# First layer moved to plain fp32 on a full-batch pairs buffer, with the Tensor, Scalar and Vector schedules re-interleaved

A Trainium2 kernel in raw Bass, reviewed for correctness before it was run.

## The reference

~~~python
import numpy as np
import jax
import jax.numpy as jnp
def _softmax(x, axis=-1):
    return jax.nn.softmax(x, axis=axis)
def _gelu(x):
    return jax.nn.gelu(x, approximate=True)
def _silu(x):
    return jax.nn.silu(x)
def _sigmoid(x):
    return jax.nn.sigmoid(x)
def _layernorm(x, axis=-1, eps=1e-05):
    m = jnp.mean(x, axis=axis, keepdims=True)
    v = jnp.var(x, axis=axis, keepdims=True)
    return (x - m) / jnp.sqrt(v + eps)
def _scatter_add(tgt, idx, src, axis=0):
    return tgt.at[idx].add(src)
def _segment_sum(src, seg, n):
    return jax.ops.segment_sum(src, seg, n)
kernel_name = 'mk_dlrm_tower_d1_rec_r8_c52220'
def setup_inputs(seed: int=0):
    np.random.seed(seed)
    _w = jnp.asarray
    def _rec_inputs():
        import jax
        import jax.numpy as jnp
        _tk = jax.random.key(seed)
        ids = jnp.stack([jax.random.randint(jax.random.fold_in(_tk, 200 + f), (512,), 0, v, jnp.int32) for f, v in enumerate([1000, 1000, 1250, 125000, 12500, 12500, 1000, 1000, 12500, 12500, 12500, 12500, 12500, 1250, 12500, 1250, 12500, 1250, 1000, 1000, 1000, 1000, 1000, 1000, 1000, 1000])], axis=1)
        tbl_0 = 0.05 * jax.random.normal(jax.random.fold_in(_tk, 500 + 0), (1000, 128), jnp.float32)
        tbl_1 = 0.05 * jax.random.normal(jax.random.fold_in(_tk, 500 + 1), (1000, 128), jnp.float32)
        tbl_2 = 0.05 * jax.random.normal(jax.random.fold_in(_tk, 500 + 2), (1250, 128), jnp.float32)
        tbl_3 = 0.05 * jax.random.normal(jax.random.fold_in(_tk, 500 + 3), (125000, 128), jnp.float32)
        tbl_4 = 0.05 * jax.random.normal(jax.random.fold_in(_tk, 500 + 4), (12500, 128), jnp.float32)
        tbl_5 = 0.05 * jax.random.normal(jax.random.fold_in(_tk, 500 + 5), (12500, 128), jnp.float32)
        tbl_6 = 0.05 * jax.random.normal(jax.random.fold_in(_tk, 500 + 6), (1000, 128), jnp.float32)
        tbl_7 = 0.05 * jax.random.normal(jax.random.fold_in(_tk, 500 + 7), (1000, 128), jnp.float32)
        tbl_8 = 0.05 * jax.random.normal(jax.random.fold_in(_tk, 500 + 8), (12500, 128), jnp.float32)
        tbl_9 = 0.05 * jax.random.normal(jax.random.fold_in(_tk, 500 + 9), (12500, 128), jnp.float32)
        tbl_10 = 0.05 * jax.random.normal(jax.random.fold_in(_tk, 500 + 10), (12500, 128), jnp.float32)
        tbl_11 = 0.05 * jax.random.normal(jax.random.fold_in(_tk, 500 + 11), (12500, 128), jnp.float32)
        tbl_12 = 0.05 * jax.random.normal(jax.random.fold_in(_tk, 500 + 12), (12500, 128), jnp.float32)
        tbl_13 = 0.05 * jax.random.normal(jax.random.fold_in(_tk, 500 + 13), (1250, 128), jnp.float32)
        tbl_14 = 0.05 * jax.random.normal(jax.random.fold_in(_tk, 500 + 14), (12500, 128), jnp.float32)
        tbl_15 = 0.05 * jax.random.normal(jax.random.fold_in(_tk, 500 + 15), (1250, 128), jnp.float32)
        tbl_16 = 0.05 * jax.random.normal(jax.random.fold_in(_tk, 500 + 16), (12500, 128), jnp.float32)
        tbl_17 = 0.05 * jax.random.normal(jax.random.fold_in(_tk, 500 + 17), (1250, 128), jnp.float32)
        tbl_18 = 0.05 * jax.random.normal(jax.random.fold_in(_tk, 500 + 18), (1000, 128), jnp.float32)
        tbl_19 = 0.05 * jax.random.normal(jax.random.fold_in(_tk, 500 + 19), (1000, 128), jnp.float32)
        tbl_20 = 0.05 * jax.random.normal(jax.random.fold_in(_tk, 500 + 20), (1000, 128), jnp.float32)
        tbl_21 = 0.05 * jax.random.normal(jax.random.fold_in(_tk, 500 + 21), (1000, 128), jnp.float32)
        tbl_22 = 0.05 * jax.random.normal(jax.random.fold_in(_tk, 500 + 22), (1000, 128), jnp.float32)
        tbl_23 = 0.05 * jax.random.normal(jax.random.fold_in(_tk, 500 + 23), (1000, 128), jnp.float32)
        tbl_24 = 0.05 * jax.random.normal(jax.random.fold_in(_tk, 500 + 24), (1000, 128), jnp.float32)
        tbl_25 = 0.05 * jax.random.normal(jax.random.fold_in(_tk, 500 + 25), (1000, 128), jnp.float32)
        _rk = jax.random.fold_in(_tk, 7)
        r_dense_proj = -0.000520686 + 1.00062 * jax.random.normal(jax.random.fold_in(_rk, 101), (512, 128), jnp.float32)
        W_top1 = 0.0405887 * jax.random.normal(jax.random.fold_in(_tk, 801), (607, 512), jnp.float32)
        W_top2 = 0.0441942 * jax.random.normal(jax.random.fold_in(_tk, 802), (512, 256), jnp.float32)
        W_top3 = 0.0625 * jax.random.normal(jax.random.fold_in(_tk, 803), (256, 1), jnp.float32)
        b_top1 = jnp.zeros((512,), jnp.float32)
        b_top2 = jnp.zeros((256,), jnp.float32)
        return (r_dense_proj, ids, tbl_0, tbl_1, tbl_2, tbl_3, tbl_4, tbl_5, tbl_6, tbl_7, tbl_8, tbl_9, tbl_10, tbl_11, tbl_12, tbl_13, tbl_14, tbl_15, tbl_16, tbl_17, tbl_18, tbl_19, tbl_20, tbl_21, tbl_22, tbl_23, tbl_24, tbl_25, W_top1, b_top1, W_top2, b_top2, W_top3)
    r_dense_proj, ids, tbl_0, tbl_1, tbl_2, tbl_3, tbl_4, tbl_5, tbl_6, tbl_7, tbl_8, tbl_9, tbl_10, tbl_11, tbl_12, tbl_13, tbl_14, tbl_15, tbl_16, tbl_17, tbl_18, tbl_19, tbl_20, tbl_21, tbl_22, tbl_23, tbl_24, tbl_25, W_top1, b_top1, W_top2, b_top2, W_top3 = _rec_inputs()
    def _L0_rec_setup():
        import jax, jax.numpy as jnp
        import numpy as np
        key = jax.random.key(seed)
        k1, k2 = jax.random.split(key)
        B, N_SPARSE, D = (2048, 26, 128)
        dense_proj = jax.random.normal(k1, (B, D), dtype=jnp.float32)
        sparse_embs = jax.random.normal(k2, (B, N_SPARSE, D), dtype=jnp.float32)
        return {'dense_proj': dense_proj, 'sparse_embs': sparse_embs}
    _L0_rec_all = _L0_rec_setup()
    _L0_rec_in = {k: v for k, v in _L0_rec_all.items() if k in ()}
    del _L0_rec_all
    return {'r_dense_proj': r_dense_proj, 'ids': ids, 'tbl_0': tbl_0, 'tbl_1': tbl_1, 'tbl_2': tbl_2, 'tbl_3': tbl_3, 'tbl_4': tbl_4, 'tbl_5': tbl_5, 'tbl_6': tbl_6, 'tbl_7': tbl_7, 'tbl_8': tbl_8, 'tbl_9': tbl_9, 'tbl_10': tbl_10, 'tbl_11': tbl_11, 'tbl_12': tbl_12, 'tbl_13': tbl_13, 'tbl_14': tbl_14, 'tbl_15': tbl_15, 'tbl_16': tbl_16, 'tbl_17': tbl_17, 'tbl_18': tbl_18, 'tbl_19': tbl_19, 'tbl_20': tbl_20, 'tbl_21': tbl_21, 'tbl_22': tbl_22, 'tbl_23': tbl_23, 'tbl_24': tbl_24, 'tbl_25': tbl_25, 'W_top1': W_top1, 'b_top1': b_top1, 'W_top2': W_top2, 'b_top2': b_top2, 'W_top3': W_top3}
def reference(r_dense_proj, ids, tbl_0, tbl_1, tbl_2, tbl_3, tbl_4, tbl_5, tbl_6, tbl_7, tbl_8, tbl_9, tbl_10, tbl_11, tbl_12, tbl_13, tbl_14, tbl_15, tbl_16, tbl_17, tbl_18, tbl_19, tbl_20, tbl_21, tbl_22, tbl_23, tbl_24, tbl_25, W_top1, b_top1, W_top2, b_top2, W_top3):
    import jax
    import jax.numpy as jnp
    def _L0_rec_ref(dense_proj, sparse_embs):
        import jax, jax.numpy as jnp
        import numpy as np
        all_vecs = jnp.concatenate([dense_proj[:, None, :], sparse_embs], axis=1)
        n = all_vecs.shape[1]
        interactions = jnp.einsum('bnd,bmd->bnm', all_vecs, all_vecs)
        rows, cols = np.triu_indices(n, k=1)
        interact_flat = interactions[:, rows, cols]
        return jnp.concatenate([dense_proj, interact_flat], axis=1)
    e = jnp.stack([tbl_0[ids[:, 0]], tbl_1[ids[:, 1]], tbl_2[ids[:, 2]], tbl_3[ids[:, 3]], tbl_4[ids[:, 4]], tbl_5[ids[:, 5]], tbl_6[ids[:, 6]], tbl_7[ids[:, 7]], tbl_8[ids[:, 8]], tbl_9[ids[:, 9]], tbl_10[ids[:, 10]], tbl_11[ids[:, 11]], tbl_12[ids[:, 12]], tbl_13[ids[:, 13]], tbl_14[ids[:, 14]], tbl_15[ids[:, 15]], tbl_16[ids[:, 16]], tbl_17[ids[:, 17]], tbl_18[ids[:, 18]], tbl_19[ids[:, 19]], tbl_20[ids[:, 20]], tbl_21[ids[:, 21]], tbl_22[ids[:, 22]], tbl_23[ids[:, 23]], tbl_24[ids[:, 24]], tbl_25[ids[:, 25]]], axis=1)
    z = _L0_rec_ref(r_dense_proj, e)
    z = z.reshape(z.shape[0], -1)
    h = jnp.concatenate([z, r_dense_proj], axis=1)
    h = jnp.maximum(h @ W_top1 + b_top1, 0.0)
    h = jnp.maximum(h @ W_top2 + b_top2, 0.0)
    y = h @ W_top3
    return y
_drawn_inputs = setup_inputs
def setup_inputs(seed=0):
    import zlib
    import numpy as np
    out = dict(_drawn_inputs(seed))
    spreads = {'b_top1': (0.0, 0.1), 'b_top2': (0.0, 0.1)}
    factors = {}
    for name, (base, spread) in spreads.items():
        noise = np.random.default_rng([zlib.crc32(name.encode()), seed]).standard_normal(out[name].shape)
        drawn = base * np.exp(spread * noise) if base else spread * noise
        out[name] = jnp.asarray(drawn.astype(out[name].dtype))
    for name, factor in factors.items():
        out[name] = (out[name] * factor).astype(out[name].dtype)
    return out
~~~

## The kernel before

This version passed the check below.

~~~python
import concourse.bass as bass
from concourse import mybir
from contextlib import ExitStack
BATCH = 512
DIM = 128
TABLES = 26
VECS = TABLES + 1
TILE = 128
TILES = BATCH // TILE
HALF = TILE // 2
HID1 = 512
HID2 = 256
S1 = HID1 // 128
S2 = HID2 // 128
QUADS = 4
PER_QUAD = HALF // QUADS
CHUNKS = 5
DENSE = CHUNKS
PREFIX = [1, 6, 11, 16]
CUT = [5, 10, 15, 20]
SUFFIX = [22, 17, 0, 5]
PICKED = 7
PICK_ROWS = 1000
PER_PART = 8
PICK_PARTS = PICK_ROWS // PER_PART
PIECE = PER_PART // 2
GATHERED = TABLES - PICKED
GROUPS = [(f, min(4, GATHERED - f)) for f in range(0, GATHERED, 4)]
NG = len(GROUPS)
PARTS = [(0, 256), (256, 128), (384, 64), (448, 64)]
BATCHES = [(0, 256), (256, 128), (384, 128)]
PARTS_OF = [[0], [1], [2, 3]]
def build_dlrm(nc, a, y_out):
    fp32 = mybir.dt.float32
    fp32r = mybir.dt.float32r
    fp16 = mybir.dt.float16
    i32 = mybir.dt.int32
    ALU = mybir.AluOpType
    ACT = mybir.ActivationFunctionType
    ctx = ExitStack()
    with ctx:
        def sb(name, shape, dt=fp32):
            return ctx.enter_context(nc.sbuf_tensor(name, shape, dt))
        def bank(name):
            return ctx.enter_context(nc.psum_tensor(name, [128, 512], fp32))
        def sem(name):
            return ctx.enter_context(nc.semaphore(name))
        ids = sb("ids", [128, TILES, GATHERED], i32)
        rows = [sb(f"rows{i}", [128, GATHERED, DIM]) for i in range(2)]
        vecs = sb("vecs", [128, BATCH, VECS])
        dense = sb("dense", [128, BATCH])
        dense_hi = sb("dense_hi", [128, BATCH], fp32r)
        dense_lo = sb("dense_lo", [128, BATCH], fp32r)
        pairs = [sb(f"pairs{i}", [128, CHUNKS, HALF]) for i in range(2)]
        pairs_hi = sb("pairs_hi", [128, CHUNKS, BATCH], fp32r)
        pairs_lo = sb("pairs_lo", [128, CHUNKS, BATCH], fp32r)
        w1 = sb("w1", [128, CHUNKS + 1, HID1])
        w1_dense2 = sb("w1_dense2", [128, 2, HID1])
        w1_hi = sb("w1_hi", [128, CHUNKS + 1, HID1], fp32r)
        w1_lo = sb("w1_lo", [128, CHUNKS + 1, HID1], fp32r)
        w2 = sb("w2", [128, S1, HID2])
        w3 = sb("w3", [128, S2])
        b1 = sb("b1", [128, S1])
        b2 = sb("b2", [128, S2])
        identity = sb("identity", [128, 128])
        h1 = sb("h1", [128, S1, 256])
        h2 = sb("h2", [128, S2, 256])
        y = sb("y", [1, BATCH])
        first_row = sb("first_row", [PICK_PARTS, 1])
        pick_ids = [sb(f"pick_ids{i}", [PICK_PARTS, BATCH], i32) for i in range(2)]
        offset = [sb(f"offset{i}", [PICK_PARTS, BATCH], fp16) for i in range(2)]
        table = [sb(f"table{i}", [PICK_PARTS, PER_PART, DIM]) for i in range(2)]
        table_hi = [sb(f"table_hi{i}", [PICK_PARTS, PER_PART, DIM], fp32r) for i in range(2)]
        table_lo = [sb(f"table_lo{i}", [PICK_PARTS, PER_PART, DIM], fp32r) for i in range(2)]
        onehot = [sb(f"onehot{i}", [PICK_PARTS, PIECE, BATCH], fp32r) for i in range(2)]
        turned = [bank(f"turned{i}") for i in range(2)]
        gram = [bank(f"gram{i}") for i in range(2)]
        shared = [bank(f"shared{i}") for i in range(2)]
        h2_sum = bank("h2_sum")
        y_sum = bank("y_sum")
        ids_in = sem("ids_in")
        first_in = sem("first_in")
        dense_in = sem("dense_in")
        w1_in = sem("w1_in")
        w1d_in = sem("w1d_in")
        w2_in = sem("w2_in")
        small_in = sem("small_in")
        pick_ids_in = [sem(f"pick_ids_in{i}") for i in range(2)]
        table_in = [sem(f"table_in{i}") for i in range(2)]
        rows_in = [[sem(f"rows_in{i}_{g}") for g in range(NG)] for i in range(2)]
        ident_zero = sem("ident_zero")
        ident_ready = sem("ident_ready")
        pairs_zero = sem("pairs_zero")
        w1_dense_ready = sem("w1_dense_ready")
        w1_hi_ready = sem("w1_hi_ready")
        w1_lo_ready = sem("w1_lo_ready")
        dense_hi_ready = sem("dense_hi_ready")
        dense_lo_ready = sem("dense_lo_ready")
        dense_placed = sem("dense_placed")
        table_hi_ready = sem("table_hi_ready")
        table_lo_ready = sem("table_lo_ready")
        offset_ready = sem("offset_ready")
        onehot_ready = sem("onehot_ready")
        piece_used = sem("piece_used")
        picked_placed = sem("picked_placed")
        turned_ready = sem("turned_ready")
        turned_placed = sem("turned_placed")
        gram_ready = sem("gram_ready")
        suffix_act = sem("suffix_act")
        suffix_dve = sem("suffix_dve")
        pairs_act = sem("pairs_act")
        pairs_dve = sem("pairs_dve")
        pairs_hi_ready = sem("pairs_hi_ready")
        pairs_lo_ready = sem("pairs_lo_ready")
        h1_sum_ready = sem("h1_sum_ready")
        h1_ready = sem("h1_ready")
        h2_sum_ready = sem("h2_sum_ready")
        h2_ready = sem("h2_ready")
        y_sum_ready = sem("y_sum_ready")
        y_ready = sem("y_ready")
        y_stored = sem("y_stored")
        block = ctx.enter_context(nc.Block())
        def load_pick_ids(eng, u):
            if u >= 2:
                eng.wait_ge(offset_ready, u - 1)
            eng.dma_start(pick_ids[u % 2][:, :], a["pick_ids"][u:u + 1, :].to_broadcast([PICK_PARTS, BATCH])
                          ).then_inc(pick_ids_in[u % 2], 16)
        def load_table(eng, u):
            if u >= 2:
                eng.wait_ge(table_hi_ready, u - 1)
                eng.wait_ge(table_lo_ready, u - 1)
            eng.dma_start(table[u % 2][:, :, :],
                          a[f"tbl_{GATHERED + u}"].rearrange("(p r) d -> p r d", r=PER_PART)
                          ).then_inc(table_in[u % 2], 16)
        @block.sync
        def _(sp):
            sp.dma_start(ids[:, :, :], a["ids"]).then_inc(ids_in, 16)
            load_table(sp, 0)
            load_table(sp, 1)
            sp.dma_start(dense[:, :], a["dense_t"]).then_inc(dense_in, 16)
            load_pick_ids(sp, 1)
            sp.dma_start(w1_dense2[:, :, :], a["w1_dense"]).then_inc(w1d_in, 16)
            sp.dma_start(b1[:, :], a["b1"]).then_inc(small_in, 16)
            sp.dma_start(b2[:, :], a["b2"]).then_inc(small_in, 16)
            sp.dma_start(w3[:, :], a["w3"]).then_inc(small_in, 16)
            sp.dma_start(w1[:, 0:CHUNKS, :], a["w1_pairs"]).then_inc(w1_in, 16)
            for u in range(2, PICKED):
                load_pick_ids(sp, u)
                load_table(sp, u)
            sp.dma_start(w2[:, :, :], a["w2"]).then_inc(w2_in, 16)
            sp.wait_ge(y_ready, len(BATCHES))
            sp.dma_start(y_out, y[:, :]).then_inc(y_stored, 16)
            sp.wait_ge(y_stored, 16)
        @block.gpsimd
        def _(pool):
            nc.gpsimd.memset(identity[:, :], 0.0).then_inc(ident_zero, 1)
            pool.wait_ge(ident_zero, 1)
            nc.gpsimd.affine_select(out=identity[:, :], in_=identity[:, :], compare_op=ALU.not_equal,
                                    fill=1.0, base=0, pattern=[[-1, 128]],
                                    channel_multiplier=1).then_inc(ident_ready, 1)
            pool.wait_ge(ids_in, 16)
            for t in range(TILES):
                for g, (f0, n) in enumerate(GROUPS):
                    if t >= 2:
                        pool.wait_ge(turned_ready, NG * (t - 2) + g + 1)
                    for f in range(f0, f0 + n):
                        pool.indirect_dma_start(
                            rows[t % 2][:, f, :], None, a[f"tbl_{f}"],
                            bass.IndirectOffsetOnAxis(ids[:, t, f:f + 1], 0)).then_inc(rows_in[t % 2][g], 16)
        @block.tensor
        def _(pe):
            def pick(u):
                if u >= 2:
                    pe.wait_ge(picked_placed, u - 1)
                for half in range(2):
                    for part in range(2):
                        if half == 0 and part == 0:
                            pe.wait_ge(table_hi_ready, u + 1)
                        if half == 0 and part == 1:
                            pe.wait_ge(table_lo_ready, u + 1)
                        side = (table_hi, table_lo)[part][u % 2]
                        for k in range(PIECE):
                            c = half * PIECE + k
                            if part == 0:
                                pe.wait_ge(onehot_ready, PER_PART * u + c + 1)
                            last = nc.tensor.matmul(shared[u % 2][:, :], side[:, c, :], onehot[half][:, k, :],
                                                    start=c == 0 and part == 0,
                                                    stop=c == PER_PART - 1 and part == 1)
                    last.then_inc(piece_used, 1)
            def turn(t, g):
                k = t * NG + g
                f0, n = GROUPS[g]
                pe.wait_ge(rows_in[t % 2][g], 16 * n * (t // 2 + 1))
                if k >= 2:
                    pe.wait_ge(turned_placed, k - 1)
                for u in range(n):
                    last = nc.tensor.transpose(turned[k % 2][:, u * 128:(u + 1) * 128],
                                               rows[t % 2][:, f0 + u, :], identity[:, :])
                last.then_inc(turned_ready, 1)
            def products(t, half):
                if half == 0:
                    pe.wait_ge(turned_placed, NG * (t + 1))
                if t == 0 and half == 0:
                    pe.wait_ge(dense_placed, 1)
                    pe.wait_ge(picked_placed, PICKED)
                if t >= 1:
                    pe.wait_ge(pairs_act, 2 * t + half - 1)
                    pe.wait_ge(pairs_dve, 2 * t + half - 1)
                for i in range(PER_QUAD):
                    for j in range(QUADS):
                        x = vecs[:, t * TILE + half * HALF + PER_QUAD * j + i, :]
                        last = nc.tensor.matmul(gram[half][32 * j:32 * j + VECS, i * VECS:(i + 1) * VECS],
                                                x, x, start=True, stop=True)
                last.then_inc(gram_ready, 1)
            def layer1(p):
                b0, n = PARTS[p]
                cols = slice(b0, b0 + n)
                for s in range(S1):
                    if s >= 2 or p == 3:
                        pe.wait_ge(h1_ready, S1 * p + s - 1)
                    o = slice(s * 128, (s + 1) * 128)
                    out = shared[s % 2][:, (s // 2) * n:(s // 2) * n + n]
                    for c in [DENSE] + list(range(CHUNKS)):
                        if p == 0 and s == 0 and c == DENSE:
                            pe.wait_ge(dense_hi_ready, 1)
                            pe.wait_ge(dense_lo_ready, 1)
                            pe.wait_ge(w1_hi_ready, CHUNKS + 1)
                            pe.wait_ge(w1_lo_ready, CHUNKS + 1)
                        if s == 0 and c == 0:
                            pe.wait_ge(pairs_hi_ready, (b0 + n) // HALF)
                            pe.wait_ge(pairs_lo_ready, (b0 + n) // HALF)
                        hi = dense_hi[:, cols] if c == DENSE else pairs_hi[:, c, cols]
                        lo = dense_lo[:, cols] if c == DENSE else pairs_lo[:, c, cols]
                        nc.tensor.matmul(out, w1_hi[:, c, o], hi, start=c == DENSE, stop=False)
                        nc.tensor.matmul(out, w1_hi[:, c, o], lo, start=False, stop=False)
                        last = nc.tensor.matmul(out, w1_lo[:, c, o], hi, start=False, stop=c == CHUNKS - 1)
                    last.then_inc(h1_sum_ready, 1)
            def later_layers(b):
                n = BATCHES[b][1]
                if b == 0:
                    pe.wait_ge(w2_in, 16)
                for o in range(S2):
                    for s in range(S1):
                        if o == 0:
                            pe.wait_ge(h1_ready, S1 * PARTS_OF[b][-1] + s + 1)
                        last = nc.tensor.matmul(h2_sum[:, o * n:(o + 1) * n],
                                                w2[:, s, o * 128:(o + 1) * 128], h1[:, s, 0:n],
                                                start=s == 0, stop=s == S1 - 1)
                last.then_inc(h2_sum_ready, 1)
                if b == 0:
                    pe.wait_ge(small_in, 48)
                pe.wait_ge(h2_ready, b + 1)
                for o in range(S2):
                    last = nc.tensor.matmul(y_sum[0:1, 0:n], w3[:, o:o + 1], h2[:, o, 0:n],
                                            start=o == 0, stop=o == S2 - 1)
                last.then_inc(y_sum_ready, 1)
            pick(0)
            pe.wait_ge(ident_ready, 1)
            pick(1)
            for g in range(NG):
                turn(0, g)
                pick(g + 2)
            turn(1, 0)
            turn(1, 1)
            products(0, 0)
            products(0, 1)
            for g in range(2, NG):
                turn(1, g)
            products(1, 0)
            products(1, 1)
            layer1(0)
            later_layers(0)
            for g in range(NG):
                turn(2, g)
            products(2, 0)
            products(2, 1)
            layer1(1)
            later_layers(1)
            for g in range(NG):
                turn(3, g)
            products(3, 0)
            products(3, 1)
            layer1(2)
            layer1(3)
            later_layers(2)
        def place_pairs(eng, copy, h, js, suffix_sem):
            def put(j, q, first, rows_n, cols_n):
                src = gram[h % 2][32 * j:32 * j + rows_n, 0:PER_QUAD * VECS].rearrange("n (i m) -> n m i", m=VECS)
                dst = pairs[h % 2][32 * q:32 * q + rows_n, CHUNKS - cols_n:CHUNKS, PER_QUAD * j:PER_QUAD * (j + 1)]
                return copy(dst, src[:, first + CHUNKS - cols_n:first + CHUNKS, :])
            for j in js:
                for q in range(QUADS):
                    last = put(j, q, SUFFIX[q], VECS, CHUNKS)
            last.then_inc(suffix_sem, 1)
            eng.wait_ge(suffix_sem, h + 1)
            for j in js:
                for q in range(QUADS):
                    last = put(j, q, PREFIX[q], CUT[q], CHUNKS)
            return last
        @block.scalar
        def _(act):
            def place_turned(t, g):
                k = t * NG + g
                f0, n = GROUPS[g]
                act.wait_ge(turned_ready, k + 1)
                nc.scalar.copy(vecs[:, t * TILE:(t + 1) * TILE, 1 + f0:1 + f0 + n].rearrange("d b n -> d n b"),
                               turned[k % 2][:, 0:n * 128].rearrange("d (n b) -> d n b", n=n)
                               ).then_inc(turned_placed, 1)
            def split_table(u):
                act.wait_ge(table_in[u % 2], 16 * (u // 2 + 1))
                if u >= 2:
                    act.wait_ge(piece_used, 2 * (u - 1))
                nc.scalar.copy(table_hi[u % 2][:, :, :], table[u % 2][:, :, :]).then_inc(table_hi_ready, 1)
            def place_picked(u):
                act.wait_ge(piece_used, 2 * (u + 1))
                nc.scalar.copy(vecs[:, :, 1 + GATHERED + u], shared[u % 2][:, :]).then_inc(picked_placed, 1)
            def act_pairs(h):
                act.wait_ge(gram_ready, h + 1)
                if h >= 2:
                    act.wait_ge(pairs_lo_ready, h - 1)
                place_pairs(act, nc.scalar.copy, h, (0, 2), suffix_act).then_inc(pairs_act, 1)
                act.wait_ge(pairs_act, h + 1)
                act.wait_ge(pairs_dve, h + 1)
                nc.scalar.copy(pairs_hi[:, :, h * HALF:(h + 1) * HALF], pairs[h % 2][:, :, :]
                               ).then_inc(pairs_hi_ready, 1)
            def relu1(b, p):
                p0, n = PARTS[p]
                at = p0 - BATCHES[b][0]
                for s in range(S1):
                    act.wait_ge(h1_sum_ready, S1 * p + s + 1)
                    nc.scalar.activation(h1[:, s, at:at + n], shared[s % 2][:, (s // 2) * n:(s // 2) * n + n],
                                         ACT.Relu, bias=b1[:, s:s + 1]).then_inc(h1_ready, 1)
            act.dma_start(first_row[:, :], a["first_row"]).then_inc(first_in, 16)
            load_pick_ids(act, 0)
            split_table(0)
            split_table(1)
            act.wait_ge(dense_in, 16)
            nc.scalar.copy(dense_hi[:, :], dense[:, :]).then_inc(dense_hi_ready, 1)
            place_picked(0)
            split_table(2)
            for u in range(1, PICKED):
                place_picked(u)
                if u + 2 < PICKED:
                    split_table(u + 2)
                if u - 1 < NG:
                    place_turned(0, u - 1)
                if u == 3:
                    act.wait_ge(w1_in, 16)
                if 3 <= u < 3 + 3:
                    for c in (2 * (u - 3), 2 * (u - 3) + 1):
                        if c == DENSE:
                            act.wait_ge(w1_dense_ready, 1)
                        nc.scalar.copy(w1_hi[:, c, :], w1[:, c, :]).then_inc(w1_hi_ready, 1)
            place_turned(1, 0)
            place_turned(1, 1)
            act.wait_ge(pairs_zero, 2)
            act_pairs(0)
            act_pairs(1)
            for g in range(2, NG):
                place_turned(1, g)
            act_pairs(2)
            act_pairs(3)
            act.wait_ge(small_in, 48)
            relu1(0, 0)
            for g in range(NG):
                place_turned(2, g)
            act_pairs(4)
            act_pairs(5)
            relu1(1, 1)
            for g in range(NG):
                place_turned(3, g)
            act_pairs(6)
            act_pairs(7)
            relu1(2, 2)
            relu1(2, 3)
        @block.vector
        def _(dve):
            def relu2(b):
                b0, n = BATCHES[b]
                dve.wait_ge(h2_sum_ready, b + 1)
                for o in range(S2):
                    last = nc.vector.tensor_scalar(h2[:, o, 0:n], h2_sum[:, o * n:(o + 1) * n],
                                                   b2[:, o:o + 1], 0.0, ALU.add, ALU.max)
                last.then_inc(h2_ready, 1)
                dve.wait_ge(y_sum_ready, b + 1)
                nc.vector.tensor_copy(y[:, b0:b0 + n], y_sum[0:1, 0:n]).then_inc(y_ready, 1)
            def dve_pairs(h):
                dve.wait_ge(gram_ready, h + 1)
                if h >= 2:
                    dve.wait_ge(pairs_hi_ready, h - 1)
                    dve.wait_ge(pairs_lo_ready, h - 1)
                place_pairs(dve, nc.vector.tensor_copy, h, (1, 3), suffix_dve).then_inc(pairs_dve, 1)
                dve.wait_ge(pairs_hi_ready, h + 1)
                cols = slice(h * HALF, (h + 1) * HALF)
                nc.vector.tensor_tensor(pairs_lo[:, :, cols], pairs[h % 2][:, :, :],
                                        pairs_hi[:, :, cols].bitcast(fp32), ALU.subtract).then_inc(pairs_lo_ready, 1)
            def compare(u, half):
                if u >= 1:
                    dve.wait_ge(piece_used, 2 * (u - 1) + half + 1)
                for k in range(PIECE):
                    nc.vector.tensor_scalar(onehot[half][:, k, :], offset[u % 2][:, :], float(half * PIECE + k),
                                            None, ALU.is_equal).then_inc(onehot_ready, 1)
            for i in range(2):
                nc.vector.memset(pairs[i][:, :, :], 0.0).then_inc(pairs_zero, 1)
            dve.wait_ge(first_in, 16)
            for u in range(PICKED):
                dve.wait_ge(pick_ids_in[u % 2], 16 * (u // 2 + 1))
                nc.vector.tensor_scalar(offset[u % 2][:, :], pick_ids[u % 2][:, :], first_row[:, 0:1], None,
                                        ALU.subtract).then_inc(offset_ready, 1)
                dve.wait_ge(offset_ready, u + 1)
                compare(u, 0)
                dve.wait_ge(table_hi_ready, u + 1)
                if u >= 2:
                    dve.wait_ge(piece_used, 2 * (u - 1))
                nc.vector.tensor_tensor(table_lo[u % 2][:, :, :], table[u % 2][:, :, :],
                                        table_hi[u % 2][:, :, :].bitcast(fp32), ALU.subtract).then_inc(table_lo_ready, 1)
                compare(u, 1)
                if u == 2:
                    dve.wait_ge(w1d_in, 16)
                    nc.vector.tensor_tensor(w1[:, DENSE, :], w1_dense2[:, 0, :], w1_dense2[:, 1, :],
                                            ALU.add).then_inc(w1_dense_ready, 1)
            dve.wait_ge(dense_hi_ready, 1)
            nc.vector.tensor_copy(vecs[:, :, 0], dense[:, :]).then_inc(dense_placed, 1)
            nc.vector.tensor_tensor(dense_lo[:, :], dense[:, :], dense_hi[:, :].bitcast(fp32),
                                    ALU.subtract).then_inc(dense_lo_ready, 1)
            dve.wait_ge(w1_in, 16)
            dve.wait_ge(w1_dense_ready, 1)
            for c in range(CHUNKS + 1):
                dve.wait_ge(w1_hi_ready, c + 1)
                nc.vector.tensor_tensor(w1_lo[:, c, :], w1[:, c, :], w1_hi[:, c, :].bitcast(fp32),
                                        ALU.subtract).then_inc(w1_lo_ready, 1)
            dve.wait_ge(pairs_zero, 2)
            dve_pairs(0)
            dve_pairs(1)
            dve_pairs(2)
            dve_pairs(3)
            dve.wait_ge(small_in, 48)
            relu2(0)
            dve_pairs(4)
            dve_pairs(5)
            relu2(1)
            dve_pairs(6)
            dve_pairs(7)
            relu2(2)
def kernel(**inputs):
    import numpy as _np
    import concourse.bacc as _bacc
    from concourse import mybir as _mybir
    from concourse.bass_utils import run_bass_kernel_spmd as _run
    x = {k: _np.asarray(v) for k, v in inputs.items()}
    W1 = x["W_top1"]
    row_of = {}
    for n in range(VECS):
        for m in range(n + 1, VECS):
            row_of[n, m] = DIM + len(row_of)
    n_pairs = len(row_of)
    w1_pairs = _np.zeros((128, CHUNKS, HID1), W1.dtype)
    for q in range(QUADS):
        for c in range(CHUNKS):
            for n in range(VECS):
                m = (PREFIX if n < CUT[q] else SUFFIX)[q] + c
                k = row_of.pop((min(n, m), max(n, m)), None)
                if k is not None:
                    w1_pairs[32 * q + n, c] = W1[k]
    assert not row_of
    ids = x["ids"]
    arrays = {
        "ids": ids[:, :GATHERED].reshape(TILES, 128, GATHERED).transpose(1, 0, 2),
        "pick_ids": ids[:, GATHERED:].T,
        "first_row": PER_PART * _np.arange(PICK_PARTS, dtype=_np.float32)[:, None],
        "dense_t": x["r_dense_proj"].T,
        "w1_dense": _np.stack([W1[:DIM], W1[DIM + n_pairs:]], axis=1),
        "w1_pairs": w1_pairs,
        "w2": x["W_top2"].reshape(S1, 128, HID2).transpose(1, 0, 2),
        "w3": x["W_top3"].reshape(S2, 128).T,
        "b1": x["b_top1"].reshape(S1, 128).T,
        "b2": x["b_top2"].reshape(S2, 128).T,
    }
    for f in range(TABLES):
        arrays[f"tbl_{f}"] = x[f"tbl_{f}"]
    nc = _bacc.Bacc("TRN2", target_bir_lowering=False, num_devices=1)
    arrays = {k: _np.ascontiguousarray(v) for k, v in arrays.items()}
    aps = {k: nc.dram_tensor(f"in_{k}", v.shape, _mybir.dt.from_np(v.dtype), kind="ExternalInput").ap()
           for k, v in arrays.items()}
    y_out = nc.dram_tensor("out_y", (BATCH, 1), _mybir.dt.float32, kind="ExternalOutput").ap()
    build_dlrm(nc, aps, y_out.rearrange("b o -> o b"))
    r = _run(nc, [{f"in_{k}": v for k, v in arrays.items()}], core_ids=[0])
    return r.results[0]["out_y"]
~~~

## The change

The change drops the fp32r hi/lo split of the first layer's operands. Layer 1 now multiplies fp32 `w1`, `w1_dense`, `dense` and `pairs` directly, which removes the split copies and subtractions on ScalarE and VectorE. `pairs` becomes one buffer over the whole batch, so no half-tile waits for an earlier half to be consumed. Transposes are threaded between products and layers so that TensorE has work while the other engines evacuate PSUM, and the last two half-tiles of pairs are placed before the second batch's later layers.

~~~diff
--- before.py
+++ after.py
@@ -14,9 +14,8 @@
 S2 = HID2 // 128
 QUADS = 4
 PER_QUAD = HALF // QUADS
 CHUNKS = 5
-DENSE = CHUNKS
 PREFIX = [1, 6, 11, 16]
 CUT = [5, 10, 15, 20]
 SUFFIX = [22, 17, 0, 5]
 PICKED = 7
@@ -26,11 +25,9 @@
 PIECE = PER_PART // 2
 GATHERED = TABLES - PICKED
 GROUPS = [(f, min(4, GATHERED - f)) for f in range(0, GATHERED, 4)]
 NG = len(GROUPS)
-PARTS = [(0, 256), (256, 128), (384, 64), (448, 64)]
 BATCHES = [(0, 256), (256, 128), (384, 128)]
-PARTS_OF = [[0], [1], [2, 3]]
 def build_dlrm(nc, a, y_out):
     fp32 = mybir.dt.float32
     fp32r = mybir.dt.float32r
     fp16 = mybir.dt.float16
@@ -48,17 +45,12 @@
         ids = sb("ids", [128, TILES, GATHERED], i32)
         rows = [sb(f"rows{i}", [128, GATHERED, DIM]) for i in range(2)]
         vecs = sb("vecs", [128, BATCH, VECS])
         dense = sb("dense", [128, BATCH])
-        dense_hi = sb("dense_hi", [128, BATCH], fp32r)
-        dense_lo = sb("dense_lo", [128, BATCH], fp32r)
-        pairs = [sb(f"pairs{i}", [128, CHUNKS, HALF]) for i in range(2)]
-        pairs_hi = sb("pairs_hi", [128, CHUNKS, BATCH], fp32r)
-        pairs_lo = sb("pairs_lo", [128, CHUNKS, BATCH], fp32r)
-        w1 = sb("w1", [128, CHUNKS + 1, HID1])
+        pairs = sb("pairs", [128, CHUNKS, BATCH])
+        w1 = sb("w1", [128, CHUNKS, HID1])
+        w1_dense = sb("w1_dense", [128, HID1])
         w1_dense2 = sb("w1_dense2", [128, 2, HID1])
-        w1_hi = sb("w1_hi", [128, CHUNKS + 1, HID1], fp32r)
-        w1_lo = sb("w1_lo", [128, CHUNKS + 1, HID1], fp32r)
         w2 = sb("w2", [128, S1, HID2])
         w3 = sb("w3", [128, S2])
         b1 = sb("b1", [128, S1])
         b2 = sb("b2", [128, S2])
@@ -91,12 +83,8 @@
         ident_zero = sem("ident_zero")
         ident_ready = sem("ident_ready")
         pairs_zero = sem("pairs_zero")
         w1_dense_ready = sem("w1_dense_ready")
-        w1_hi_ready = sem("w1_hi_ready")
-        w1_lo_ready = sem("w1_lo_ready")
-        dense_hi_ready = sem("dense_hi_ready")
-        dense_lo_ready = sem("dense_lo_ready")
         dense_placed = sem("dense_placed")
         table_hi_ready = sem("table_hi_ready")
         table_lo_ready = sem("table_lo_ready")
         offset_ready = sem("offset_ready")
@@ -109,10 +97,8 @@
         suffix_act = sem("suffix_act")
         suffix_dve = sem("suffix_dve")
         pairs_act = sem("pairs_act")
         pairs_dve = sem("pairs_dve")
-        pairs_hi_ready = sem("pairs_hi_ready")
-        pairs_lo_ready = sem("pairs_lo_ready")
         h1_sum_ready = sem("h1_sum_ready")
         h1_ready = sem("h1_ready")
         h2_sum_ready = sem("h2_sum_ready")
         h2_ready = sem("h2_ready")
@@ -135,16 +121,16 @@
         @block.sync
         def _(sp):
             sp.dma_start(ids[:, :, :], a["ids"]).then_inc(ids_in, 16)
             load_table(sp, 0)
+            load_pick_ids(sp, 1)
             load_table(sp, 1)
             sp.dma_start(dense[:, :], a["dense_t"]).then_inc(dense_in, 16)
-            load_pick_ids(sp, 1)
             sp.dma_start(w1_dense2[:, :, :], a["w1_dense"]).then_inc(w1d_in, 16)
             sp.dma_start(b1[:, :], a["b1"]).then_inc(small_in, 16)
             sp.dma_start(b2[:, :], a["b2"]).then_inc(small_in, 16)
             sp.dma_start(w3[:, :], a["w3"]).then_inc(small_in, 16)
-            sp.dma_start(w1[:, 0:CHUNKS, :], a["w1_pairs"]).then_inc(w1_in, 16)
+            sp.dma_start(w1[:, :, :], a["w1_pairs"]).then_inc(w1_in, 16)
             for u in range(2, PICKED):
                 load_pick_ids(sp, u)
                 load_table(sp, u)
             sp.dma_start(w2[:, :, :], a["w2"]).then_inc(w2_in, 16)
@@ -211,45 +197,48 @@
                         x = vecs[:, t * TILE + half * HALF + PER_QUAD * j + i, :]
                         last = nc.tensor.matmul(gram[half][32 * j:32 * j + VECS, i * VECS:(i + 1) * VECS],
                                                 x, x, start=True, stop=True)
                 last.then_inc(gram_ready, 1)
-            def layer1(p):
-                b0, n = PARTS[p]
+            def layer1(b):
+                b0, n = BATCHES[b]
                 cols = slice(b0, b0 + n)
+                if b == 0:
+                    pe.wait_ge(dense_in, 16)
+                    pe.wait_ge(w1_in, 16)
+                    pe.wait_ge(w1_dense_ready, 1)
                 for s in range(S1):
-                    if s >= 2 or p == 3:
-                        pe.wait_ge(h1_ready, S1 * p + s - 1)
+                    if s >= 2:
+                        pe.wait_ge(h1_ready, S1 * b + s - 1)
                     o = slice(s * 128, (s + 1) * 128)
                     out = shared[s % 2][:, (s // 2) * n:(s // 2) * n + n]
-                    for c in [DENSE] + list(range(CHUNKS)):
-                        if p == 0 and s == 0 and c == DENSE:
-                            pe.wait_ge(dense_hi_ready, 1)
-                            pe.wait_ge(dense_lo_ready, 1)
-                            pe.wait_ge(w1_hi_ready, CHUNKS + 1)
-                            pe.wait_ge(w1_lo_ready, CHUNKS + 1)
-                        if s == 0 and c == 0:
-                            pe.wait_ge(pairs_hi_ready, (b0 + n) // HALF)
-                            pe.wait_ge(pairs_lo_ready, (b0 + n) // HALF)
-                        hi = dense_hi[:, cols] if c == DENSE else pairs_hi[:, c, cols]
-                        lo = dense_lo[:, cols] if c == DENSE else pairs_lo[:, c, cols]
-                        nc.tensor.matmul(out, w1_hi[:, c, o], hi, start=c == DENSE, stop=False)
-                        nc.tensor.matmul(out, w1_hi[:, c, o], lo, start=False, stop=False)
-                        last = nc.tensor.matmul(out, w1_lo[:, c, o], hi, start=False, stop=c == CHUNKS - 1)
+                    nc.tensor.matmul(out, w1_dense[:, o], dense[:, cols], start=True, stop=False)
+                    if s == 0:
+                        pe.wait_ge(pairs_act, (b0 + n) // HALF)
+                        pe.wait_ge(pairs_dve, (b0 + n) // HALF)
+                    for c in range(CHUNKS):
+                        last = nc.tensor.matmul(out, w1[:, c, o], pairs[:, c, cols],
+                                                start=False, stop=c == CHUNKS - 1)
                     last.then_inc(h1_sum_ready, 1)
-            def later_layers(b):
+            def layer2(b):
                 n = BATCHES[b][1]
                 if b == 0:
                     pe.wait_ge(w2_in, 16)
+                else:
+                    pe.wait_ge(h2_ready, b)
                 for o in range(S2):
                     for s in range(S1):
                         if o == 0:
-                            pe.wait_ge(h1_ready, S1 * PARTS_OF[b][-1] + s + 1)
+                            pe.wait_ge(h1_ready, S1 * b + s + 1)
                         last = nc.tensor.matmul(h2_sum[:, o * n:(o + 1) * n],
                                                 w2[:, s, o * 128:(o + 1) * 128], h1[:, s, 0:n],
                                                 start=s == 0, stop=s == S1 - 1)
                 last.then_inc(h2_sum_ready, 1)
+            def layer3(b):
+                n = BATCHES[b][1]
                 if b == 0:
                     pe.wait_ge(small_in, 48)
+                else:
+                    pe.wait_ge(y_ready, b)
                 pe.wait_ge(h2_ready, b + 1)
                 for o in range(S2):
                     last = nc.tensor.matmul(y_sum[0:1, 0:n], w3[:, o:o + 1], h2[:, o, 0:n],
                                             start=o == 0, stop=o == S2 - 1)
@@ -259,35 +248,44 @@
             pick(1)
             for g in range(NG):
                 turn(0, g)
                 pick(g + 2)
-            turn(1, 0)
-            turn(1, 1)
+            for g in range(3):
+                turn(1, g)
             products(0, 0)
+            turn(1, 3)
             products(0, 1)
-            for g in range(2, NG):
-                turn(1, g)
+            turn(1, 4)
             products(1, 0)
             products(1, 1)
+            turn(2, 0)
+            turn(2, 1)
             layer1(0)
-            later_layers(0)
-            for g in range(NG):
-                turn(2, g)
+            turn(2, 2)
+            layer2(0)
+            turn(2, 3)
+            layer3(0)
+            turn(2, 4)
             products(2, 0)
             products(2, 1)
+            turn(3, 0)
+            turn(3, 1)
             layer1(1)
-            later_layers(1)
-            for g in range(NG):
-                turn(3, g)
+            turn(3, 2)
+            turn(3, 3)
+            turn(3, 4)
             products(3, 0)
             products(3, 1)
+            layer2(1)
+            layer3(1)
             layer1(2)
-            layer1(3)
-            later_layers(2)
+            layer2(2)
+            layer3(2)
         def place_pairs(eng, copy, h, js, suffix_sem):
             def put(j, q, first, rows_n, cols_n):
                 src = gram[h % 2][32 * j:32 * j + rows_n, 0:PER_QUAD * VECS].rearrange("n (i m) -> n m i", m=VECS)
-                dst = pairs[h % 2][32 * q:32 * q + rows_n, CHUNKS - cols_n:CHUNKS, PER_QUAD * j:PER_QUAD * (j + 1)]
+                b0 = h * HALF + PER_QUAD * j
+                dst = pairs[32 * q:32 * q + rows_n, CHUNKS - cols_n:CHUNKS, b0:b0 + PER_QUAD]
                 return copy(dst, src[:, first + CHUNKS - cols_n:first + CHUNKS, :])
             for j in js:
                 for q in range(QUADS):
                     last = put(j, q, SUFFIX[q], VECS, CHUNKS)
@@ -315,65 +313,56 @@
                 act.wait_ge(piece_used, 2 * (u + 1))
                 nc.scalar.copy(vecs[:, :, 1 + GATHERED + u], shared[u % 2][:, :]).then_inc(picked_placed, 1)
             def act_pairs(h):
                 act.wait_ge(gram_ready, h + 1)
-                if h >= 2:
-                    act.wait_ge(pairs_lo_ready, h - 1)
                 place_pairs(act, nc.scalar.copy, h, (0, 2), suffix_act).then_inc(pairs_act, 1)
-                act.wait_ge(pairs_act, h + 1)
-                act.wait_ge(pairs_dve, h + 1)
-                nc.scalar.copy(pairs_hi[:, :, h * HALF:(h + 1) * HALF], pairs[h % 2][:, :, :]
-                               ).then_inc(pairs_hi_ready, 1)
-            def relu1(b, p):
-                p0, n = PARTS[p]
-                at = p0 - BATCHES[b][0]
+            def relu1(b):
+                n = BATCHES[b][1]
                 for s in range(S1):
-                    act.wait_ge(h1_sum_ready, S1 * p + s + 1)
-                    nc.scalar.activation(h1[:, s, at:at + n], shared[s % 2][:, (s // 2) * n:(s // 2) * n + n],
+                    act.wait_ge(h1_sum_ready, S1 * b + s + 1)
+                    nc.scalar.activation(h1[:, s, 0:n], shared[s % 2][:, (s // 2) * n:(s // 2) * n + n],
                                          ACT.Relu, bias=b1[:, s:s + 1]).then_inc(h1_ready, 1)
+            load_pick_ids(act, 0)
             act.dma_start(first_row[:, :], a["first_row"]).then_inc(first_in, 16)
-            load_pick_ids(act, 0)
             split_table(0)
             split_table(1)
             act.wait_ge(dense_in, 16)
-            nc.scalar.copy(dense_hi[:, :], dense[:, :]).then_inc(dense_hi_ready, 1)
+            nc.scalar.copy(vecs[:, :, 0], dense[:, :]).then_inc(dense_placed, 1)
             place_picked(0)
             split_table(2)
             for u in range(1, PICKED):
                 place_picked(u)
                 if u + 2 < PICKED:
                     split_table(u + 2)
                 if u - 1 < NG:
                     place_turned(0, u - 1)
-                if u == 3:
-                    act.wait_ge(w1_in, 16)
-                if 3 <= u < 3 + 3:
-                    for c in (2 * (u - 3), 2 * (u - 3) + 1):
-                        if c == DENSE:
-                            act.wait_ge(w1_dense_ready, 1)
-                        nc.scalar.copy(w1_hi[:, c, :], w1[:, c, :]).then_inc(w1_hi_ready, 1)
-            place_turned(1, 0)
-            place_turned(1, 1)
-            act.wait_ge(pairs_zero, 2)
+            for g in range(3):
+                place_turned(1, g)
+            act.wait_ge(pairs_zero, 1)
             act_pairs(0)
+            place_turned(1, 3)
+            place_turned(1, 4)
             act_pairs(1)
-            for g in range(2, NG):
-                place_turned(1, g)
             act_pairs(2)
             act_pairs(3)
+            place_turned(2, 0)
+            place_turned(2, 1)
             act.wait_ge(small_in, 48)
-            relu1(0, 0)
-            for g in range(NG):
-                place_turned(2, g)
+            relu1(0)
+            place_turned(2, 2)
+            place_turned(2, 3)
+            place_turned(2, 4)
             act_pairs(4)
             act_pairs(5)
-            relu1(1, 1)
-            for g in range(NG):
-                place_turned(3, g)
+            place_turned(3, 0)
+            place_turned(3, 1)
+            relu1(1)
+            place_turned(3, 2)
+            place_turned(3, 3)
+            place_turned(3, 4)
             act_pairs(6)
             act_pairs(7)
-            relu1(2, 2)
-            relu1(2, 3)
+            relu1(2)
         @block.vector
         def _(dve):
             def relu2(b):
                 b0, n = BATCHES[b]
@@ -385,24 +374,15 @@
                 dve.wait_ge(y_sum_ready, b + 1)
                 nc.vector.tensor_copy(y[:, b0:b0 + n], y_sum[0:1, 0:n]).then_inc(y_ready, 1)
             def dve_pairs(h):
                 dve.wait_ge(gram_ready, h + 1)
-                if h >= 2:
-                    dve.wait_ge(pairs_hi_ready, h - 1)
-                    dve.wait_ge(pairs_lo_ready, h - 1)
                 place_pairs(dve, nc.vector.tensor_copy, h, (1, 3), suffix_dve).then_inc(pairs_dve, 1)
-                dve.wait_ge(pairs_hi_ready, h + 1)
-                cols = slice(h * HALF, (h + 1) * HALF)
-                nc.vector.tensor_tensor(pairs_lo[:, :, cols], pairs[h % 2][:, :, :],
-                                        pairs_hi[:, :, cols].bitcast(fp32), ALU.subtract).then_inc(pairs_lo_ready, 1)
             def compare(u, half):
                 if u >= 1:
                     dve.wait_ge(piece_used, 2 * (u - 1) + half + 1)
                 for k in range(PIECE):
                     nc.vector.tensor_scalar(onehot[half][:, k, :], offset[u % 2][:, :], float(half * PIECE + k),
                                             None, ALU.is_equal).then_inc(onehot_ready, 1)
-            for i in range(2):
-                nc.vector.memset(pairs[i][:, :, :], 0.0).then_inc(pairs_zero, 1)
             dve.wait_ge(first_in, 16)
             for u in range(PICKED):
                 dve.wait_ge(pick_ids_in[u % 2], 16 * (u // 2 + 1))
                 nc.vector.tensor_scalar(offset[u % 2][:, :], pick_ids[u % 2][:, :], first_row[:, 0:1], None,
@@ -415,33 +395,22 @@
                 nc.vector.tensor_tensor(table_lo[u % 2][:, :, :], table[u % 2][:, :, :],
                                         table_hi[u % 2][:, :, :].bitcast(fp32), ALU.subtract).then_inc(table_lo_ready, 1)
                 compare(u, 1)
                 if u == 2:
-                    dve.wait_ge(w1d_in, 16)
-                    nc.vector.tensor_tensor(w1[:, DENSE, :], w1_dense2[:, 0, :], w1_dense2[:, 1, :],
-                                            ALU.add).then_inc(w1_dense_ready, 1)
-            dve.wait_ge(dense_hi_ready, 1)
-            nc.vector.tensor_copy(vecs[:, :, 0], dense[:, :]).then_inc(dense_placed, 1)
-            nc.vector.tensor_tensor(dense_lo[:, :], dense[:, :], dense_hi[:, :].bitcast(fp32),
-                                    ALU.subtract).then_inc(dense_lo_ready, 1)
-            dve.wait_ge(w1_in, 16)
-            dve.wait_ge(w1_dense_ready, 1)
-            for c in range(CHUNKS + 1):
-                dve.wait_ge(w1_hi_ready, c + 1)
-                nc.vector.tensor_tensor(w1_lo[:, c, :], w1[:, c, :], w1_hi[:, c, :].bitcast(fp32),
-                                        ALU.subtract).then_inc(w1_lo_ready, 1)
-            dve.wait_ge(pairs_zero, 2)
-            dve_pairs(0)
-            dve_pairs(1)
-            dve_pairs(2)
-            dve_pairs(3)
+                    nc.vector.memset(pairs[:, :, :], 0.0).then_inc(pairs_zero, 1)
+            dve.wait_ge(w1d_in, 16)
+            nc.vector.tensor_tensor(w1_dense[:, :], w1_dense2[:, 0, :], w1_dense2[:, 1, :],
+                                    ALU.add).then_inc(w1_dense_ready, 1)
+            dve.wait_ge(pairs_zero, 1)
+            for h in range(4):
+                dve_pairs(h)
             dve.wait_ge(small_in, 48)
             relu2(0)
             dve_pairs(4)
             dve_pairs(5)
-            relu2(1)
             dve_pairs(6)
             dve_pairs(7)
+            relu2(1)
             relu2(2)
 def kernel(**inputs):
     import numpy as _np
     import concourse.bacc as _bacc
~~~

## The check

The check is the build for the chip, then a run in the instruction-level simulator with its race detector on. The run must end, and the outputs must be finite and agree with the reference within bounds. The ways it can end:

A. it passes
B. a data race: two accesses to the same memory (SBUF, PSUM or DRAM) that nothing orders, a PSUM bank conflict among them
C. a semaphore race: a wait that different increments can meet, or an increment or clear that is not ordered with a wait and can change what the wait sees
D. deadlock or hang: instructions wait on each other for ever, whether the build finds the cycle, the simulator stops, or the run times out
E. NaN or inf turns up in an output or on the way
F. wrong values: finite, but they differ from the reference by more than the check allows
G. a read of memory that was never written or still holds another tile's data, or an access out of bounds
H. the build refuses the kernel: no space, an operand or instruction that the hardware rules do not allow, or a check of the builder such as low-precision accumulation
I. the chip stops the program with an error

## The review, before the run

The riskiest part is the new order on three engines, so deadlock comes first.

**Transposes.** `turn` waits `turned_placed >= k-1`, and ScalarE places in the same monotone k order.
- `turn(1,2)` (k=7) needs 6, which is `place_turned(1,0)`, issued before `act_pairs(0)`.
- `turn(1,3)` needs 7 and `turn(1,4)` needs 8. Both are met by the three placements before `act_pairs(0)`, so PE does not depend on a later ACT step.
- `products(1,0)` needs 10. ACT places (1,3) and (1,4) before `act_pairs(1)`.
- `turn(2,2)` needs 11 and `turn(2,3)` needs 12. Both are placed before `relu1(0)`.
- `turn(2,4)` needs 13, which is (2,2), placed after `relu1(0)`. That step needs only `layer1(0)`.
- `turn(3,4)` needs 18, which is (3,2), placed after `relu1(1)`. That step needs only `layer1(1)`, already issued.

**VectorE order.** It runs pairs 0–3, `relu2(0)`, pairs 4–7, `relu2(1)`, `relu2(2)`. PE issues `layer3(0)` before `products(2,0)`, and both `products(3,*)` before `layer2(1)`. The two orders agree and no cycle is found.

**`gram`.** Half h reuses the bank of h-2. The waits `pairs_act` and `pairs_dve` at `2 * t + half - 1` equal h-1, so both readers of h-2 are done. ACT takes quadrants 0 and 2 and DVE takes 1 and 3, so their simultaneous reads share no bank-quadrant.

**`shared`.**
- Within a batch, s=2 and s=3 wait `h1_ready >= S1 * b + s - 1`, so the earlier reader of that bank is done.
- At a batch's s=0 and s=1 there is no explicit wait. `layer2(b-1)` has already waited `h1_ready` up to `4b`, which covers all four reads of the preceding batch.
- For b=0, `products(0,0)` waited `picked_placed` 7, so the picks have left both banks.
- Each bank holds one open accumulation group at a time.

**`h1` (one buffer).** `relu1(1)` overwrites what `layer2(0)` reads. Its `h1_sum_ready >= 5` comes from `layer1(1)`, which follows `layer3(0)` and its `h2_ready` wait. That in turn follows the completion of `layer2(0)`. The same chain protects `relu1(2)` from `layer2(1)`.

**`h2_sum`, `y_sum`, `h2`.** `layer2(b)` waits `h2_ready >= b` and `layer3(b)` waits `y_ready >= b`. `relu2(b)` waits `y_sum_ready` before the next overwrite of `h2`.

**`pairs`.**
- DVE clears it once, at u == 2. Both writers wait `pairs_zero` 1.
- Every column is then filled by one half only, so there is no reuse. The overlapping suffix and prefix writes are separated by the existing `suffix_sem` wait.
- PE waits `(b0 + n) // HALF`, that is 4, 6 and 8, on both semaphores before reading.
- Rows 27–31 of each quadrant stay zero against zero weights.

**`vecs`.** Column 0 is now written by ACT after `dense_in`, and PE still waits `dense_placed`. `place_turned(1,*)` may overlap `products(0,*)`, but it writes batch rows 128–255 while the products read 0–127.

**Inputs.**
- `layer1(0)` waits `dense_in`, `w1_in` and `w1_dense_ready`. `w1_dense` is written after `w1d_in`.
- `w2_in` and `small_in` 48 are waited before use.
- The moved `load_pick_ids` and `first_row` DMAs use separate semaphores, so their order does not matter.

**`rows`.** Pool waits `turned_ready`, still incremented in k order, and the counts `16 * n * (t // 2 + 1)` are unchanged.

**Build and shapes.** No name from the removed hi/lo set survives. `w1` is [128,5,512], like `w1_pairs`. A `put` destination is rows × 5 × 16, matching its source. SBUF use is about 165 KiB per partition, within the usable size the Trainium skill gives in "SBUF — State Buffer". Eight PSUM banks are used, as before.

**Numerics.** Layer 1 loses the dropped lo×lo term and becomes plain fp32, so accuracy should not fall. The dense rows of W1 are still summed once.

The place that deserves the least trust is reuse of `shared` at a batch's s=0 and s=1, which rests only on the preceding `layer2`. With the issued order 0, 1, 2 it holds.

A 92%, B 3%, C 1%, D 2%, E 0.3%, F 0.7%, G 0.3%, H 0.5%, I 0.2%

Forecast: A

## The result

The version passed the check.

## Why

The version before passed the same check, so the parts carried over unchanged are backed by that run. These are the table picks, the one-hot compares, the gathers, and the order of the suffix writes before the prefix writes, kept by `eng.wait_ge(suffix_sem, h + 1)`; their destination in `pairs` is new. What had to hold anew was the order across engines, the reuse of PSUM banks and the single `pairs` buffer. The slips below were not run.

**VectorE against TensorE.** This is the tightest part of the new schedule. VectorE runs `dve_pairs(6)` and `dve_pairs(7)` before `relu2(1)`. `dve_pairs(6)` waits `gram_ready` 7, which comes from `products(3, 0)`. TensorE issues `products(3, 0)` and `products(3, 1)` before `layer2(1)` and `layer3(1)`, so `relu2(1)` can be reached.
- Slip: move only `relu2(1)` below `dve_pairs(7)` and leave `layer3(1)` before `products(3, 0)`. TensorE would then stop at `pe.wait_ge(h2_ready, b + 1)` for 2. VectorE would stop ahead of that increment, waiting for `gram_ready` 7. That is a deadlock.

**Threaded transposes.** `pe.wait_ge(turned_placed, k - 1)` must never need a placement that ScalarE makes only after work TensorE has yet to issue.
- `turn(1, 4)` is k = 9 and needs eight placements: five of tile 0 and `place_turned(1, 0)` to `place_turned(1, 2)`. All stand before `act_pairs(0)`.
- `turn(3, 4)` is k = 19 and needs 18, the last being `place_turned(3, 2)` after `relu1(1)`. `relu1(1)` needs only `layer1(1)`, already issued.
- Slip: put `turn(2, 4)` before `layer1(0)`. It needs 13, and the 13th placement follows `relu1(0)`, which needs `layer1(0)`. That is a deadlock.

**The `shared` banks.** The clause `p == 3` is gone because `PARTS` is gone. It was needed where `layer1(3)` followed `layer1(2)` directly. Now each `layer1(b)` after the first comes after `layer2(b-1)`, which has waited `pe.wait_ge(h1_ready, S1 * b + s + 1)` up to 4 or 8. All four reads of the earlier batch are then done.
- Slip: call `layer1(1)` straight after `layer1(0)`. Its first matmul, on `dense`, would write `shared[0]` while `relu1(0)` may still read columns 256 to 511 of that bank. Its wait for `pairs_act` 6 would then never be met, because `products(2, 0)` and `products(2, 1)` come later on TensorE.

**`h1`, `h2`, `h2_sum` and `y_sum`.** `relu1(1)` overwrites `h1` only after `h1_sum_ready` 5. That comes from `layer1(1)`, issued after `layer2(0)` and `layer3(0)`. `pe.wait_ge(h2_ready, b)` and `pe.wait_ge(y_ready, b)` guard the two PSUM sums. `relu2` waits `y_sum_ready` before the next write of `h2`.

**`gram` and `pairs`.** `products` waits `2 * t + half - 1` on `pairs_act` and `pairs_dve`, so both readers of half h - 2 have finished. ScalarE reads quadrants 0 and 2 and VectorE reads 1 and 3; the Trainium skill, "PSUM — Partial Sum Buffer", allows different quadrants of one bank at the same time.

`pairs` columns are never reused, so the dropped waits on consumption are not missed. Layer 1 waits 4, 6 and 8 halves. The memset still matters: each `put` fills at most 27 of 32 partitions, and rows 27 to 31 meet zero weights. Without the memset, layer 1 would read rows 27 to 31, which were never written.

**Numbers.** fp32 operands replace three fp32r products that left out lo times lo. The weights and index map are unchanged.

The pass does not settle the size of the error, any gain in speed, or whether the added `h2_ready` and `y_ready` waits in `layer2` and `layer3` are needed. By the printed order, `layer3(b-1)` already waits for the same `h2_ready` count, so the one in `layer2` looks redundant.

## On a chip

Nothing shown is a run on a chip, so the speed of the new schedule and the chip's own rounding of the fp32 matmuls stay open. By the Trainium skill, "PSUM — Partial Sum Buffer", two engines meeting in one bank and quadrant raise an error there; the quadrant split in `act_pairs` and `dve_pairs` and the waits on `shared` and `turned` avoid that as far as the code shows.

## The review in hindsight

The forecast was right. The step that decided it was setting the engine orders side by side: "PE issues `layer3(0)` before `products(2,0)`, and both `products(3,*)` before `layer2(1)`", matched with VectorE's pairs 4 to 7 before `relu2(1)`. The `turned_placed` counts, worked out for the moved transposes, closed another way to a deadlock.

Its choice of least trusted place was sound. The first two `layer1` groups of a batch have no wait of their own on `shared`, and it named the `layer2` wait that stands in for one. Its "rests only on the preceding `layer2`" is too strong: `products(2, 0)` and `products(3, 0)`, issued before `layer1(1)` and `layer1(2)`, also wait for placements that ScalarE makes after `relu1(0)` and `relu1(1)`.

One number is off. The tiles add up to 163,668 bytes per partition, about 160 KiB, where the review says "about 165 KiB". This changes nothing: by the same count the version before needed about 200 KiB, and it built.

## What to carry to other kernels

When work is re-interleaved over several in-order engines, write each engine's new order side by side and check every wait count against what the other engine issues earlier; a step moved on one engine usually needs its partner moved too. When a special-case wait such as `p == 3` is deleted, find the call order that made it necessary, show that this order is gone, and name the wait that now covers each reuse. When a reused buffer becomes a full-size one, check that no part of it is reused and that a consumption wait guarded nothing else before dropping that wait; rows that are read but not otherwise written still need their clear and the wait on it.
